# A change to a kernel

A Trainium2 kernel in Tile. Each change is traced through the code before it is run; then its result is given, and at the end why.

## The kernel

This version passes the check below. Parts that the changes do not touch are left out, as marked.

~~~python
import math
from contextlib import ExitStack
import concourse.bass as bass
import concourse.tile as tile
from concourse import mybir
from concourse.bass import ds, ts
from concourse.masks import make_identity
from concourse._compat import with_exitstack
F32 = mybir.dt.float32
I32 = mybir.dt.int32
F32R = mybir.dt.float32r
F8 = mybir.dt.float8e4
AF = mybir.ActivationFunctionType
ALU = mybir.AluOpType
P = 128
EPS = 1e-5
TINY = 2.0**-126
@with_exitstack
def retention_ffn_sandwich(
    ctx: ExitStack,
    tc: tile.TileContext,
    x: bass.AP,
# ... lines 23 to 37 left out
):
    nc = tc.nc
    NT, D = x.shape
    I = gate_w.shape[1]
    NC = D // P
    NI = I // P
    TB = 512
    NS = TB // P
    NB = NT // TB
    Q = 32
    NQ = P // Q
    const = ctx.enter_context(tc.tile_pool(name="const", bufs=1))
    wpool = ctx.enter_context(tc.tile_pool(name="weights", bufs=1))
    xpool = ctx.enter_context(tc.tile_pool(name="x", bufs=2 * NS))
    big = ctx.enter_context(tc.tile_pool(name="big", bufs=1))
    work = ctx.enter_context(tc.tile_pool(name="work", bufs=2))
    small = ctx.enter_context(tc.tile_pool(name="small", bufs=3))
    dram = ctx.enter_context(tc.tile_pool(name="dram", bufs=2 * NS, space=bass.MemoryType.DRAM))
    ps_a = ctx.enter_context(tc.tile_pool(name="ps_a", bufs=1, space=bass.MemoryType.PSUM))
    ps_f = ctx.enter_context(tc.tile_pool(name="ps_f", bufs=2, space=bass.MemoryType.PSUM))
    ps_d = ctx.enter_context(tc.tile_pool(name="ps_d", bufs=1, space=bass.MemoryType.PSUM))
    class InOrder:
        def __init__(self, engine):
            self.engine = engine
        def __getattr__(self, name):
            op = getattr(self.engine, name)
            return lambda *args, **kwargs: tc.keep_in_program_order(op(*args, **kwargs))
    pe, dve, act, pool, sp = (
        InOrder(e) for e in (nc.tensor, nc.vector, nc.scalar, nc.gpsimd, nc.sync)
    )
    def load_x(t, s, queues):
        xt = xpool.tile([P, D], F32, tag="x", name=f"x_{t}_{s}")
        w = D // len(queues)
        for h, queue in enumerate(queues):
            queue.dma_start(xt[:, ts(h, w)], x[ds(t * TB + s * P, P), ts(h, w)])
        return xt
    x_first = [load_x(0, s, [sp, act]) for s in range(NS)]
    def load_const(src, cols, name):
        t = const.tile([P, cols], F32, tag=name, name=name)
        act.dma_start(t, src)
        return t
    def load_square(src, name):
        w = wpool.tile([P, NC, D], F32, tag=name, name=name)
        v = src.rearrange("(c p) f -> p c f", p=P)
        for h in range(2):
            sp.dma_start(w[:, 2 * h : 2 * h + 2, :], v[:, 2 * h : 2 * h + 2, :])
        return w
    beta_sb = load_const(beta, NC, "beta_sb")
    wv_sb = load_square(wvT, "wv_sb")
    wq_sb = load_square(wqT, "wq_sb")
    gamma_sb = load_const(gamma, NC, "gamma_sb")
    lnb_sb = load_const(lnb, NC, "lnb_sb")
# ... lines 90 to 92 left out
    gate_sb = wpool.tile([P, NC, I], F32R, tag="gate_sb", name="gate_sb")
    up_sb = wpool.tile([P, NC, I], F32R, tag="up_sb", name="up_sb")
    down_sb = wpool.tile([P, NI, D], F32R, tag="down_sb", name="down_sb")
# ... lines 96 to 98 left out
    PW = 2 * NC * P
# ... lines 100 to 106 left out
    ident = const.tile([P, P], F32, tag="ident", name="ident")
    make_identity(nc, ident)
    mean_r = const.tile([P, P], F32R, tag="mean_r", name="mean_r")
    mean_w = mean_r.bitcast(F32)
    dve.memset(mean_w, 1.0 / D)
    eps_sb = const.tile([P, 1], F32, tag="eps_sb", name="eps_sb")
    dve.memset(eps_sb, EPS)
    neg_low = const.tile([P, 1], F32, tag="neg_low", name="neg_low")
    dve.memset(neg_low, -(2.0**-6))
    low_unit = const.tile([P, 1], F32, tag="low_unit", name="low_unit")
    dve.memset(low_unit, 1.5 * 2.0**14)
    neg_max = const.tile([P, 1], F32, tag="neg_max", name="neg_max")
    dve.memset(neg_max, -448.0)
    nhalf = const.tile([P, NS], F32, tag="nhalf", name="nhalf")
    dve.memset(nhalf, -0.5)
    carry = const.tile([P, NC], F32, tag="carry", name="carry")
    NF = 2 * NI
    over = const.tile([P, NF], F32, tag="over", name="over")
    total = const.tile([P, 1], F32, tag="total", name="total")
    lam = const.tile([P, NC], F32, tag="lam", name="lam")
    act.activation(lam[:, 0:1], eps_sb, AF.Exp)
    def decay():
        act.activation(lam, beta_sb, AF.Exp, scale=-math.log(2.0))
        dve.tensor_scalar(lam, lam, -1.0, 1.0, ALU.mult, ALU.add)
        dve.tensor_scalar(lam, lam, TINY, 1.0, ALU.max, ALU.min)
    def scratch(n):
        t = big.tile([P, 4, PW], F32, tag="x1n", name=f"scr_{n}", bufs=2)
        return [t[:, j, :] for j in range(4)]
    s0, s1 = scratch(0), scratch(1)
    s2 = work.tile([P, PW], F32, tag="xn", name="scr_2", bufs=1)
    NFIRST = 8
# ... lines 138 to 140 left out
    freed_by = [
        max((m for m in range(n) if places[n][0] in places[m]), default=None)
        for n in range(len(pieces))
    ]
    def as_dst(z, n):
        return z.rearrange("p (a b) -> p a b", a=pieces[n][0].shape[1])
    def load_piece(n):
        sp.dma_start(as_dst(parts[places[n][0]], n), pieces[n][1])
    def round_weights():
        def unit(n):
            w, c = (parts[k] for k in places[n])
            dve.tensor_scalar(c.bitcast(I32), w.bitcast(I32), 0x7F800000, None, ALU.bitwise_and)
            open_units.append((n, c))
        def finish(n):
            w, c = (parts[k] for k in places[n])
            if any(m == n for m, _ in open_units):
                units()
            dve.tensor_tensor(w, w, c, ALU.add)
            yield
            dve.tensor_tensor(pieces[n][0], as_dst(w, n), as_dst(c, n), ALU.subtract)
            for m in range(n + 1, len(pieces)):
                if freed_by[m] == n:
                    load_piece(m)
            yield
        unit(0)
        yield
        for n in range(len(pieces)):
            if n + 1 < len(pieces):
                unit(n + 1)
                yield
            yield from finish(n)
    open_units = []
    rounding = round_weights()
    def units():
        while open_units:
            _, c = open_units.pop(0)
            act.activation(c, c, AF.Relu, bias=neg_low)
            act.activation(c, c, AF.Identity, scale=1.5 * 2.0**20, bias=low_unit)
    def rounds(n, now=True):
        for _ in range(n):
            next(rounding, None)
            if now:
                units()
    def find_over():
        k = 0
        for j in range(4):
            for w in (gate_sb, up_sb, down_sb):
                v = w[:, ts(j, NI // 4), :] if w is down_sb else w[:, :, ts(j, I // 4)]
                for sign in (1.0, -1.0):
                    tag = "ret" if k >= 6 else "xn"
                    seen = work.tile(list(v.shape), F8, tag=tag, name=f"seen_{k}", bufs=2 if k >= 6 else 1)
                    act.activation(
                        seen, v.bitcast(F32), AF.Relu, bias=neg_max, scale=sign,
                        accum_out=over[:, k : k + 1], saturate=False,
                    )
                    k += 1
                    yield
    search = find_over()
    def pass_over():
        dve.reduce_sum(total, over, mybir.AxisListType.X)
        po = ps_tile("over_all")
        pe.matmul(po[:, :1], mean_w, total, start=True, stop=True)
        dve.tensor_scalar(total, po[:, :1], 3e38, 3e38, ALU.mult, ALU.mult)
        dve.tensor_scalar(total, total, 0.0, None, ALU.mult)
        dve.tensor_scalar(ds_sb, ds_sb, total, None, ALU.add)
    def stats(src, mv):
        st = small.tile([P, 6], F32, tag="st", name="st")
        dve.bn_stats(st, src)
        dve.bn_aggr(mv, st)
    def rstd_in_place(var, n):
        pool.tensor_scalar(var, var, EPS, 1.0, ALU.add, ALU.mult)
        pool.tensor_tensor(var, var, nhalf[:, :n], ALU.pow)
    def moments(src):
        mv = small.tile([P, 2], F32, tag="mv", name="mv")
        stats(src, mv)
        rstd_in_place(mv[:, 1:2], 1)
        return mv
    def center_scale(dst, src, mv):
        dve.tensor_scalar(dst, src, mv[:, 0:1], mv[:, 1:2], ALU.subtract, ALU.mult)
    def shift_scale(dst, src, mv):
        nb = small.tile([P, 1], F32, tag="nb", name="nb", bufs=1)
        act.activation(nb, mv[:, 0:1], AF.Identity, scale=-1.0)
        act.activation(nb, nb, AF.Identity, scale=mv[:, 1:2])
        act.activation(dst, src, AF.Identity, bias=nb, scale=mv[:, 1:2])
    def project(po, w, col, parts, tokens=slice(None)):
        out = po.rearrange("p (g j) -> p g j", j=Q) if len(parts[0].shape) == 4 else po
        for c in range(NC):
            for h, part in enumerate(parts):
                pe.matmul(
                    out[:, tokens], w[:, c, ts(col, P)], part[:, c, tokens],
                    start=(c == 0 and h == 0), stop=(c == NC - 1 and h == len(parts) - 1),
                )
    homes = {"pa0": ps_a, "pa1": ps_a, "pf": ps_f, "pd0": ps_d, "pd1": ps_d, "pd2": ps_d, "pd3": ps_d}
    pa_turn = [1]
    def ps_tile(name, home="pa"):
        if home == "pa":
            pa_turn[0] = 1 - pa_turn[0]
            home = f"pa{pa_turn[0]}"
        elif home[:2] == "pa":
            pa_turn[0] = int(home[2])
        return homes[home].tile([P, TB], F32, tag=home, name=name)
    def turn(src, name, home="pa"):
        pt = ps_tile(name, home).rearrange("p (c j) -> p c j", c=NC)
        for c in range(NC):
            pe.transpose(pt[:, c, :], src[:, ts(c, P)], ident)
        return pt
    def turn_by_blocks(dst, src, tag, name):
        t = work.tile([P, NQ, NC, Q], F32, tag=tag, name=name)
        dve.transpose(t, src.rearrange("p (c a i) -> p a c i", c=NC, a=NQ))
        m = dram.tile([P, NQ, NC, Q], F32, tag="turn", name=f"m{name}", bufs=2)
        for b in range(NQ):
            sp.dma_start(
                m[:, b].rearrange("(a i) c j -> i a (c j)", a=NQ),
                t[ts(b, Q)].rearrange("i a c j -> i a (c j)"),
            )
        sp.dma_start(dst, m)
    FAST = 3
    H = TB // 2
    order = [("v", j) for j in (1, 6, 2, 7, 4, 5, 3)]
    order += [("q", j) for j in (1, 6, 2, 7, 4, 5, 3)]
    order += [("g", j) for j in (1, 2, 6, 7, 4, 5, 3)]
    banks = {"v": {1: 0, 6: 1, 5: 0}, "q": {1: 1, 6: 0, 5: 1}, "g": {1: 0, 6: 0, 5: 1}}
    squares = {"v": (wvT, wv_sb), "q": (wqT, wq_sb), "g": (wgT, lambda: wg_sb)}
    operands = {}
    def weight_sums():
        for k, (src, w) in squares.items():
            w = w() if callable(w) else w
            v = src.rearrange("(c p) f -> p c f", p=P)
            a11, a12, a21, a22 = (w[:, i : i + 2, o : o + H] for o in (0, H) for i in (0, 2))
            operands[k] = {1: v[:, 0:2, 0:H], 2: v[:, 2:4, 0:H], 4: v[:, 2:4, H:D]}
            done = {}
            for j, x, y, op in (
                (5, a21, a22, ALU.add), (6, 5, a11, ALU.subtract),
                (7, a11, a21, ALU.subtract), (3, a12, 6, ALU.subtract),
            ):
                t = work.tile([P, D], F32, tag="tok", name=f"sum_{k}{j}", bufs=4)
                done[j] = t.rearrange("p (c f) -> p c f", c=2)
                x, y = (done[o] if isinstance(o, int) else o for o in (x, y))
                dve.tensor_tensor(done[j], x, y, op)
                operands[k][j] = dram.tile([P, 2, H], F32, tag=f"sum_{k}{j}", name=f"dsum_{k}{j}", bufs=1)
                sp.dma_start(operands[k][j], done[j])
                yield
    sums = weight_sums()
    RING = 4
    total_products = len(order) * (NB - FAST)
    fetched = [0]
    def fetch_weights():
        n = fetched[0]
        if n < total_products:
            k, j = order[n % len(order)]
            sp.dma_start(w_ring[:, n % RING], operands[k][j])
            fetched[0] += 1
    class Retention:
        def __init__(self, t, xt=None):
            self.t = t
            self.xt = xt or [load_x(t, s, [sp]) for s in range(NS)]
            self.mv = small.tile([P, NS, 2], F32, tag="mv4", name=f"mv4_{t}", bufs=2)
            self.pv, self.pq, self.pg, self.ret, self.g = {}, {}, {}, {}, {}
            self.po, self.mvo, self.x1n, self.ptx, self.kept = {}, {}, {}, {}, {}
            self.center = shift_scale if t < 2 else center_scale
            self.fast = t >= FAST
            self.made = 0
        def stats(self, s):
            stats(self.xt[s], self.mv[:, s, :])
        def rstd(self, s=None):
            if s is None:
                rstd_in_place(self.mv[:, :, 1], NS)
            else:
                rstd_in_place(self.mv[:, s, 1:2], 1)
        def new_xnT(self):
            self.xnT = big.tile([P, TB // Q, NC, Q], F32, tag="xnT", name=f"xnT_{self.t}")
            self.by_chunk = self.xnT.rearrange("p g c j -> p c g j")
        def shift(self):
            mean, rstd = self.mv[:, :, 0], self.mv[:, :, 1]
            pool.tensor_scalar(mean, mean, -1.0, 1.0, ALU.mult, ALU.mult)
            pool.tensor_tensor(mean, mean, rstd, ALU.mult)
        def norm_x(self, s, shifted=False):
            if self.t < 3:
                xn = work.tile([P, D], F32, tag="tok", name=f"xn_{self.t}_{s}", bufs=4)
            else:
                self.pair = work.tile([P, 2, D], F32, tag="xn", name=f"xn_{self.t}_{s}", bufs=1)
                xn = self.pair[:, 0, :]
            if shifted:
                mean, rstd = self.mv[:, s, 0:1], self.mv[:, s, 1:2]
                act.activation(xn, self.xt[s], AF.Identity, bias=mean, scale=rstd)
            else:
                center_scale(xn, self.xt[s], self.mv[:, s, :])
            self.x1n[s] = xn
        def turn_x(self, s, home="pa"):
            self.ptx[s] = turn(self.x1n.pop(s), f"ptx_{self.t}_{s}", home)
        def keep_x(self, s, copy=act.copy):
            copy(self.by_chunk[:, :, ts(s, NQ)], self.ptx.pop(s).rearrange("p c (b j) -> p c b j", j=Q))
        def send_x(self, s):
            if s == 0:
                self.m = dram.tile([TB, D], F32, tag="turn_x", name=f"mx_{self.t}", bufs=2)
            if self.t < 3:
                sq = work.tile([P, D], F32, tag="ret", name=f"xs_{self.t}_{s}")
            else:
                sq = self.pair[:, 1, :]
            dve.transpose(
                sq.rearrange("p (a c j) -> p a c j", a=NQ, c=NC),
                self.x1n.pop(s).rearrange("p (c a i) -> p a c i", c=NC, a=NQ),
            )
            sp.dma_start(self.m[ts(s, P), :], sq)
        def fetch_x(self):
            for a in range(NQ):
                sp.dma_start(
                    self.xnT[ts(a, Q)].rearrange("p g c j -> p g (c j)"),
                    self.m[:, ts(a, P)].rearrange("(g i) f -> i g f", i=Q),
                )
        def input_sums(self, *which):
            x = self.by_chunk
            b11, b12, b21, b22 = (
                x[:, i : i + 2, g : g + TB // Q // 2, :] for i in (0, 2) for g in (0, TB // Q // 2)
            )
            ts_ = [t_sums[:, k].rearrange("p c (g j) -> p c g j", j=Q) for k in range(4)]
            self.right = {1: b11, 2: b21, 3: b22, 5: ts_[0], 6: ts_[1], 7: ts_[2], 4: ts_[3]}
            ops = {1: (ts_[0], b12, b11), 2: (ts_[1], b22, ts_[0]), 3: (ts_[2], b22, b12), 4: (ts_[3], b21, ts_[1])}
            for k in which:
                dst, x, y = ops[k]
                pool.tensor_tensor(dst, x, y, ALU.subtract)
        def products(self, n=1):
            for _ in range(n):
                self.product()
        def product(self):
            k, j = order[self.made]
            n = (self.t - FAST) * len(order) + self.made
            self.made += 1
            w = w_ring[:, n % RING]
            if j in (1, 6, 5):
                bank = ps_tile(f"p{k}{j}_{self.t}", f"pa{banks[k][j]}").rearrange("p (c f) -> p c f", c=2)
                if j == 6:
                    self.bank_b = bank
                else:
                    self.bank_a = bank
            bank = self.bank_b if j in (6, 7, 4) else self.bank_a
            for o in range(2):
                out_ = bank[:, o]
                if len(self.right[j].shape) == 4:
                    out_ = out_.rearrange("p (g j) -> p g j", j=Q)
                for c in range(2):
                    pe.matmul(
                        out_, w[:, c, ts(o, P)], self.right[j][:, c],
                        start=(j in (1, 6, 5) and o == 0 and c == 0), stop=True,
                        skip_group_check=True,
                    )
            fetch_weights()
            c12, p1, s167 = (mids[:, m] for m in (1, 2, 3))
            if j == 1:
                act.copy(p1, bank)
            elif j == 6:
                dve.tensor_tensor(c12, bank, p1, ALU.add)
            elif j == 7:
                dve.tensor_tensor(s167, bank, p1, ALU.add)
            elif j == 2:
                self.take(k, 0, 0, bank)
            elif j == 4:
                dve.tensor_tensor(p1, bank, p1, ALU.add)
                self.take(k, 1, 0, p1)
            elif j == 5:
                dve.tensor_tensor(s167, bank, s167, ALU.add)
                self.take(k, 1, 1, s167)
            else:
                dve.tensor_tensor(c12, bank, c12, ALU.add)
                self.take(k, 0, 1, c12)
        def take(self, k, o, h, src):
            if k == "v":
                if o == h == 0:
                    self.y = big.tile([P, NC, TB], F32, tag="y", name=f"y_{self.t}")
                first = (self.t * TB) % seq == 0
                for c in (2 * o, 2 * o + 1):
# ... lines 412 to 415 left out
                    dve.tensor_tensor_scan(
                        self.y[:, c, ts(h, H)], lam[:, c : c + 1].to_broadcast([P, H]),
                        src[:, c - 2 * o], start, ALU.mult, ALU.add,
                    )
                if h:
                    dve.tensor_copy(carry[:, ts(o, 2)], self.y[:, ts(o, 2), TB - 1])
            elif k == "q":
                y = self.y[:, ts(o, 2), ts(h, H)]
                dve.tensor_tensor(y, src, y, ALU.mult)
                if o == h == 0:
                    self.sum = work.tile([P, TB], F32, tag="rstd", name=f"ysum_{self.t}", bufs=1)
                to = self.sum[:, ts(h, H)]
                if o == h:
                    pool.tensor_tensor(to, y[:, 0], y[:, 1], ALU.add)
                else:
                    pool.tensor_tensor(to, to, y[:, 0], ALU.add)
                    pool.tensor_tensor(to, to, y[:, 1], ALU.add)
            else:
                act.activation(mids[:, 2 * o + h], src, AF.Silu)
        def v(self, c, home="pa", tokens=slice(None)):
            if c not in self.pv:
                self.pv[c] = ps_tile(f"pv_{self.t}_{c}", home)
            project(self.pv[c], wv_sb, c, [self.by_chunk], tokens)
        def scan(self, c):
            home = big if self.t == 1 and c > 1 else work
            tag, bufs = ("fuse", 3) if home is big else ("ret", 2)
            self.ret[c] = ret = home.tile([P, TB], F32, tag=tag, name=f"ret_{self.t}_{c}", bufs=bufs)
            first = (self.t * TB) % seq == 0
            dve.tensor_tensor_scan(
                ret,
                lam[:, c : c + 1].to_broadcast([P, TB]),
                self.pv.pop(c),
                0.0 if first else carry[:, c : c + 1],
                ALU.mult,
                ALU.add,
            )
            dve.tensor_copy(carry[:, c : c + 1], ret[:, TB - 1 : TB])
        def q(self, c, home="pa", tokens=slice(None)):
            if c not in self.pq:
                self.pq[c] = ps_tile(f"pq_{self.t}_{c}", home)
            project(self.pq[c], wq_sb, c, [self.by_chunk], tokens)
        def y_of(self, c):
            if c == 0:
                self.y = big.tile([P, NC, TB], F32, tag="y", name=f"y_{self.t}")
                self.sum = work.tile([P, TB], F32, tag="rstd", name=f"ysum_{self.t}", bufs=1)
            y = self.y
            dve.tensor_tensor(y[:, c, :], self.pq.pop(c), self.ret.pop(c), ALU.mult)
            if c == 1:
                pool.tensor_tensor(self.sum, y[:, 0, :], y[:, 1, :], ALU.add)
            elif c > 1:
                pool.tensor_tensor(self.sum, self.sum, y[:, c, :], ALU.add)
        def halves(self):
            self.hi, self.lo = (
                work.tile([P, TB], F32R, tag="ret", name=f"half_{self.t}") for _ in range(2)
            )
            act.copy(self.hi, self.sum)
            dve.tensor_tensor(self.lo, self.sum, self.hi, ALU.subtract)
        def average(self, dst):
            if self.t == 0:
                pe.matmul(dst, mean_w, self.sum, start=True, stop=True)
            else:
                pe.matmul(dst, mean_r, self.hi, start=True, stop=False)
                pe.matmul(dst, mean_r, self.lo, start=False, stop=True)
        def mean(self):
            self.mu = ps_tile(f"mu_{self.t}", "pa1" if self.fast else "pa")
            self.average(self.mu)
        def center_y(self):
            y = self.y
            self.sum = work.tile([P, TB], F32, tag="rstd", name=f"sqsum_{self.t}", bufs=1)
            for c in range(NC):
                dve.tensor_tensor(y[:, c, :], y[:, c, :], self.mu, ALU.subtract)
                if c == 0:
                    act.activation(self.sum, y[:, 0, :], AF.Square)
                else:
                    sq = work.tile([P, TB], F32, tag="ret", name=f"sq_{self.t}_{c}")
                    act.activation(sq, y[:, c, :], AF.Square)
                    pool.tensor_tensor(self.sum, self.sum, sq, ALU.add)
        def var(self):
            var = ps_tile(f"var_{self.t}", "pa1" if self.fast else "pa")
            self.average(var)
            self.sum = work.tile([P, TB], F32, tag="rstd", name=f"rstd_{self.t}", bufs=1)
            act.activation(self.sum, var, AF.Sqrt, bias=eps_sb)
        def rstd_y(self):
            dve.reciprocal(self.sum, self.sum)
        def gate(self, c, home="pa"):
            self.pg[c] = ps_tile(f"pg_{self.t}_{c}", home)
            project(self.pg[c], wg_sb, c, [self.by_chunk])
        def silu(self, c):
            home = big if self.t == 0 and c == 3 else work
            tag = "fuse" if home is big else "sg"
            self.g[c] = home.tile([P, TB], F32, tag=tag, name=f"g_{self.t}_{c}", bufs=3)
            act.activation(self.g[c], self.pg.pop(c), AF.Silu)
        def g_of(self, c, home="pa"):
            self.gate(c, home)
            self.silu(c)
        def scale_y(self, c):
            y = self.y
            dve.scalar_tensor_tensor(
                y[:, c, :], y[:, c, :], gamma_sb[:, c : c + 1], self.sum, ALU.mult, ALU.mult
            )
        def gate_y(self, c):
            y = self.y[:, c, :]
            if self.fast:
                y = y.rearrange("p (h f) -> p h f", h=2)
                g = mids[:, 2 * (c // 2) : 2 * (c // 2) + 2, c % 2, :]
            else:
                g = self.g.pop(c)
            dve.scalar_tensor_tensor(y, y, lnb_sb[:, c : c + 1], g, ALU.add, ALU.mult)
        def z(self, c):
            self.scale_y(c)
            self.gate_y(c)
        def o(self, s, home="pa"):
            self.po[s] = ps_tile(f"po_{self.t}_{s}", home)
            for c in range(NC):
                pe.matmul(
                    self.po[s], self.y[:, c, ts(s, P)], wo_sb[:, c, :],
                    start=(c == 0), stop=(c == NC - 1),
                )
        def o_moments(self, s):
            self.mvo[s] = moments(self.po[s])
        def x1_of(self, s):
            self.x1n[s] = work.tile([P, D], F32, tag="tok", name=f"x1n_{self.t}_{s}", bufs=4)
            self.center(self.x1n[s], self.po.pop(s), self.mvo[s])
            pool.tensor_tensor(self.xt[s], self.xt[s], self.x1n[s], ALU.add)
            self.kept[s] = dram.tile([P, D], F32, tag="kept", name=f"kept_{self.t}_{s}")
            sp.dma_start(self.kept[s], self.xt[s])
        def x1_moments(self, s):
            self.mvo[s] = moments(self.xt[s])
        def x1n_of(self, s):
            self.center(self.x1n[s], self.xt[s], self.mvo.pop(s))
        def new_x1nT(self):
            self.x1nT = big.tile(
                [P, 2, NC, TB], F32R, tag="x1n", name=f"x1nT_{self.t}", bufs=2
            )
            self.pt = {}
        def turn_x1n(self, s, home="pa"):
            self.pt[s] = turn(self.x1n.pop(s), f"pt1_{self.t}_{s}", home)
        def move_x1n(self, s):
            x1n = self.x1n.pop(s)
            dst = x1n.rearrange("p (b c j) -> p b c j", b=NQ, c=NC)
            turn_by_blocks(dst, x1n, "ret", f"xs1_{self.t}_{s}")
            self.pt[s] = dst.rearrange("p b c j -> p c b j")
        def part(self, h, s):
            part = self.x1nT[:, h, :, ts(s, P)]
            if len(self.pt[s].shape) == 4:
                part = part.rearrange("p c (b j) -> p c b j", j=Q)
            return part
        def upper_of(self, s):
            act.copy(self.part(0, s), self.pt[s])
        def rest_of(self, s):
            dve.tensor_tensor(self.part(1, s), self.pt[s], self.part(0, s), ALU.subtract)
            self.pt.pop(s)
    class Ffn:
        def __init__(self, a):
            self.t, self.kept = a.t, a.kept
            self.parts = [a.x1nT[:, 0], a.x1nT[:, 1]]
            self.f, self.g = {}, {}
            self.last = self.t == NB - 1
            self.lag = 4 if self.last else 2
            if self.last:
                self.more = [
                    big.tile([P, 2, 2, TB], F32R, tag=tag, name=f"more_{tag}") for tag in ("xnT", "y")
                ]
        def gate(self, i):
            pg = ps_f.tile([P, TB], F32, tag="pf", name=f"pfg_{self.t}_{i}")
            project(pg, gate_sb, i, self.parts)
            self.g[i] = work.tile([P, TB], F32, tag="sg", name=f"gate_{self.t}_{i}", bufs=3)
            act.activation(self.g[i], pg, AF.Silu, scale=gs_sb[:, i : i + 1])
        def up(self, i):
            self.pu = ps_f.tile([P, TB], F32, tag="pf", name=f"pfu_{self.t}_{i}")
            project(self.pu, up_sb, i, self.parts)
        def fuse(self, i):
            g = self.g[i]
            dve.scalar_tensor_tensor(g, self.pu, us_sb[:, i : i + 1], g, ALU.mult, ALU.mult)
            k = i % 7
            if self.last and k > 2:
                f = self.more[(k - 3) // 2][:, (k - 3) % 2, :, :]
            else:
                f = big.tile([P, 2, TB], F32R, tag="fuse", name=f"fuse_{self.t}_{i}", bufs=3)
            act.copy(f[:, 0, :], g)
            self.f[i] = f
        def rest(self, i):
            f = self.f[i]
            dve.tensor_tensor(f[:, 1, :], self.g.pop(i), f[:, 0, :], ALU.subtract)
        def sums(self):
            self.pds = [ps_tile(f"pd_{self.t}_{s}", f"pd{s}") for s in range(NS)]
        def down(self, i, tokens=None):
            f = self.f[i]
            for s in range(NS) if tokens is None else tokens:
                for h in range(2):
                    pe.matmul(
                        self.pds[s], f[:, h, ts(s, P)], down_sb[:, i, :],
                        start=(i == 0 and h == 0), stop=(i == NI - 1 and h == 1),
                    )
        def fetch(self):
            self.x1 = []
            for s in range(NS):
                x1 = xpool.tile([P, D], F32, tag="x", name=f"x1_{self.t}_{s}")
                sp.dma_start(x1, self.kept[s])
                self.x1.append(x1)
            self.d = [None] * NS
            self.mv = small.tile([P, NS, 2], F32, tag="mv4", name=f"mvd_{self.t}", bufs=2)
        def scale(self, s):
            self.d[s] = work.tile([P, D], F32, tag="tok", name=f"d_{self.t}_{s}", bufs=4)
            dve.tensor_tensor(self.d[s], self.pds[s], ds_sb, ALU.mult)
        def stats(self, s):
            stats(self.d[s], self.mv[:, s, :])
        def rstd(self, s=None):
            if s is None:
                rstd_in_place(self.mv[:, :, 1], NS)
            else:
                rstd_in_place(self.mv[:, s, 1:2], 1)
        def shift(self):
            mean, rstd = self.mv[:, :, 0], self.mv[:, :, 1]
            pool.tensor_scalar(mean, mean, -1.0, 1.0, ALU.mult, ALU.mult)
            pool.tensor_tensor(mean, mean, rstd, ALU.mult)
        def norm_shifted(self, s):
            mean, rstd = self.mv[:, s, 0:1], self.mv[:, s, 1:2]
            act.activation(self.d[s], self.d[s], AF.Identity, bias=mean, scale=rstd)
        def rstd_by_root(self, s):
            var = self.mv[:, s, 1:2]
            act.activation(var, var, AF.Sqrt, bias=eps_sb)
            dve.reciprocal(var, var)
        def norm(self, s, center=center_scale):
            center(self.d[s], self.d[s], self.mv[:, s, :])
        def add(self, s, engine=pool):
            if engine is dve and s == NS - 1:
                return self.add_halves(s)
            engine.tensor_tensor(self.d[s], self.d[s], self.x1[s], ALU.add)
            if self.t == 0:
                late[s] = dram.tile([P, D], F32, tag="late", name=f"late_{s}", bufs=NS)
                sp.dma_start(late[s], self.d[s])
            else:
                self.store(s)
        def add_halves(self, s):
            for h, queue in enumerate((sp, act)):
                cols = ts(h, D // 2)
                dve.tensor_tensor(self.d[s][:, cols], self.d[s][:, cols], self.x1[s][:, cols], ALU.add)
                queue.dma_start(out[ds(self.t * TB + s * P, P), cols], self.d[s][:, cols])
        def store(self, s):
            sp.dma_start(out[ds(self.t * TB + s * P, P), :], self.d[s])
    late = {}
    def fetch_late():
        for s in range(NS):
            d = work.tile([P, D], F32, tag="tok", name=f"late_{s}", bufs=4)
            sp.dma_start(d, late[s])
            late[s] = d
    def store_late():
        for s in range(NS):
            act.activation(late[s], late[s], AF.Identity, bias=total)
            sp.dma_start(out[ds(s * P, P), :], late[s])
    def warm(n):
        for _ in range(n):
            pe.matmul(idle, mean_w, mean_w, start=True, stop=True)
    idle = ps_d.tile([P, P], F32, tag="pd0", name="idle")
    for n in range(4):
        load_piece(n)
    wg_sb = load_square(wgT, "wg_sb")
    a = Retention(0, x_first)
    a.new_xnT()
    warm(14)
    early, later = slice(0, TB // Q // 2), slice(TB // Q // 2, TB // Q)
    a.stats(0)
    a.rstd(0)
    for s in range(NS):
        if s + 1 < NS:
            a.stats(s + 1)
            a.rstd(s + 1)
        a.norm_x(s)
        a.turn_x(s)
        a.keep_x(s)
# ... lines 687 to 696 left out
    a.v(0, "pf", later)
    a.scan(0)
    rounds(2)
    a.v(1, "pf", later)
    a.scan(1)
    a.q(0)
    a.y_of(0)
    rounds(2)
    a.q(1)
    a.y_of(1)
    rounds(2)
    a.v(2, "pf")
    a.scan(2)
    rounds(2)
    a.q(2)
    a.y_of(2)
    rounds(2)
    a.v(3, "pf")
    a.scan(3)
    rounds(1)
    b.stats(0)
    a.q(3)
    a.y_of(3)
    for s in range(1, NS):
        b.stats(s)
    b.rstd()
    b.shift()
    a.g_of(0, "pf")
    a.mean()
    a.center_y()
    a.g_of(1, "pf")
    for s in range(NS):
        b.norm_x(s, True)
    rounds(6, now=False)
    a.gate(2, "pf")
    b.new_xnT()
# ... lines 733 to 748 left out
    b.v(1, "pf")
    b.scan(0)
    b.v(2)
    b.scan(1)
    rounds(3)
    b.v(3, "pf")
    b.scan(2)
    rounds(1)
    b.scan(3)
    a.o(0, "pd0")
    a.o_moments(0)
    rounds(1)
    a.x1_of(0)
    a.o(1, "pd1")
# ... lines 763 to 789 left out
    a.rest_of(1)
    b.y_of(0)
    a.rest_of(2)
    rounds(3, now=False)
    a.turn_x1n(3)
    a.upper_of(3)
    b.q(2, "pd0", early)
    units()
    a.rest_of(3)
    b.y_of(1)
    look = [2, 2, 2, 0, 1, 3, 3, 3, 2, 2, 2, 2]
    l = None
    for t in range(NB):
        f, n = Ffn(a), None
        fast = b is not None and b.fast
        for i in range(NI):
            if t > 0 and (t > 1 or i):
                (f if i else l).rest((i - 1) % NI)
            if t == 0 and i == 0:
                n = Retention(2)
                rounds(3, now=False)
            if l and i == 0:
                l.fetch()
            if l and i == 2:
                for s in range(NS if b else NS // 2):
                    l.scale(s)
            if l and not b and i == 3:
                for s in range(NS // 2, NS):
                    l.scale(s)
            if l and b and not fast and i == 3:
                l.norm(0)
                l.add(0)
                l.norm(1)
                l.add(1)
            if l and not b and i in (6, 7):
                for s in range(2 * i - 12, 2 * i - 10):
                    l.norm(s)
                    l.add(s)
            if fast and i == 3:
                l.stats(3)
                l.rstd()
                l.shift()
            if n and i == 6 and t > 0:
                n.stats(2)
                n.stats(3)
                n.rstd()
                if n.fast:
                    n.shift()
            if b and not fast and i == 5:
                b.z(0)
            if b and i >= 8:
                b.x1_moments(i - 8)
            f.gate(i)
            if t == 0 and i in (5, 6):
                n.norm_x(2 * i - 10, True)
                n.norm_x(2 * i - 9, True)
            for _ in range(look[i] // 2 if t == 1 else 0):
                next(search)
            if fast and i in (0, 1, 2, 3, 4, 5, 6):
                b.product()
            if fast and i == 2:
                l.stats(0)
            if fast and i == 4:
                l.norm_shifted(2)
                l.norm_shifted(3)
            if fast and i == 6:
                b.gate_y(2)
                b.gate_y(3)
            if b and t == 0 and i < 2:
                b.q(i + 2, tokens=slice(None) if i else later)
                b.y_of(i + 2)
            if b and not fast and t > 0 and i < 3:
                b.v(i + 1)
                b.scan(i + 1)
            if l and b and not fast and i == 2:
                l.stats(0)
                l.stats(1)
            if b and not fast and i == 3:
                b.halves()
                units()
                if t == 0:
                    rounds(3, now=False)
                b.g_of(0)
                b.mean()
                b.center_y()
                if t == 0:
                    n.stats(3)
                    n.rstd()
                    n.shift()
            if b and not fast and i == 4:
                b.halves()
                if t == 0:
                    rounds(3, now=False)
                b.g_of(1)
                b.var()
            if b and not fast and i == 5:
                b.g_of(2)
                b.z(1)
            if b and not fast and i == 6:
                b.g_of(3)
                b.z(2)
                if t == 0:
                    b.z(3)
            if b and 7 <= i <= 10:
                b.o(i - 7)
            if b and i == 8:
                b.new_x1nT()
            if b and i >= 8:
                b.x1n_of(i - 8)
            if b and 8 <= i < 11:
                b.move_x1n(i - 8)
            if b and i >= 9:
                b.upper_of(i - 9)
            if b and 7 <= i <= 10:
                b.o_moments(i - 7)
            if n and n.fast and i == 11:
                n.input_sums(1, 2)
            units()
            f.up(i)
            f.fuse(i)
            if b and not fast and i == 4:
                b.rstd_y()
            if n and i == 11:
                if n.fast:
                    n.products(2)
                else:
                    n.v(0)
                    n.scan(0)
                b.turn_x1n(3, "pf")
                b.upper_of(3)
            if fast and i < 6:
                b.product()
            if fast and i == 2:
                l.stats(1)
            if fast and i == 3:
                b.halves()
                l.norm_shifted(0)
                l.norm_shifted(1)
                l.add(0)
# ... lines 929 to 939 left out
            if t == 0:
                if i < 8 and i != 3:
                    rounds(3, now=False)
                f.rest(i)
                if i < 3:
                    n.stats(i)
            for _ in range((look[i] + 1) // 2 if t == 1 else 0):
                next(search)
            if l and b and not fast and i == 2:
                l.stats(2)
                l.stats(3)
                l.rstd()
            if l and not b and i in (4, 5):
                l.stats(2 * i - 8)
                l.stats(2 * i - 7)
                if i == 5:
                    l.rstd()
            if l and b and not fast and i == 3:
                l.norm(2)
                l.add(2)
                l.norm(3)
                l.add(3)
            if b and not fast and t > 0 and i < 3:
                b.q(i + 1)
                b.y_of(i + 1)
            if b and not fast and i == 6 and t > 0:
                b.z(3)
            if n and i == 5 and t == 1:
                n.stats(0)
                n.stats(1)
            if n and i == 6:
                n.new_xnT()
            if b and 7 <= i <= 10:
                b.x1_of(i - 7)
            if b and i >= 9:
                b.rest_of(i - 9)
            if n and t > 0 and 6 <= i <= 9:
                n.norm_x(i - 6, n.fast)
                n.send_x(i - 6)
            if t == 0 and i in (5, 6):
                n.send_x(2 * i - 10)
                n.send_x(2 * i - 9)
            if n and i == (9 if t else 7):
                n.fetch_x()
            if b and n and i == 11:
                b.rest_of(3)
            if n and i == 11:
                if n.fast:
                    n.product()
                    n.input_sums(3, 4)
                else:
                    n.q(0)
                    n.y_of(0)
            if i == f.lag:
                f.sums()
            if f.lag <= i < (NI if b else NI - 1):
                f.down(i - f.lag)
            elif l and i < 2 and (b or i == 0):
                l.down(NI - 2 + i if b else NI - 1)
            if b and not n and i == 11:
                b.turn_x1n(3)
                b.upper_of(3)
                b.rest_of(3)
                f.down(NI - 2)
            if fast and i < 3:
                b.product()
            if fast and i == 2:
                l.stats(2)
            if fast and i == 3:
                b.mean()
                b.center_y()
            if fast and i == 4:
                b.product()
                b.var()
                b.rstd_y()
            if n and n.fast and i == 11:
                n.product()
            if n and t > 1 and i == 5:
                n.stats(0)
                n.stats(1)
            if t == 1 and i < 2:
                for _ in range(6):
                    next(sums, None)
            if t == 1 and i == 6:
                t_sums = wpool.tile([P, 4, 2, H], F32, tag="wv_sb", name="t_sums")
                w_ring = wpool.tile([P, RING, 2, H], F32, tag="wq_sb", name="w_ring")
                mids = wpool.tile([P, 4, 2, H], F32, tag="wg_sb", name="mids")
                for _ in range(RING):
                    fetch_weights()
            if b and i == 4 and 0 < t < NB - 2:
                n = Retention(t + 2)
            if t == 2 and i == 1:
                pass_over()
            if t == 2 and i == 4:
                fetch_late()
            if t == 2 and i == 5:
                store_late()
        l, a, b = f, b, n
    l.fetch()
# ... lines 1039 to 1050 left out
    for s in range(NS):
        l.scale(s)
        l.stats(s)
        l.rstd_by_root(s)
        if s < NS - 1:
            l.norm(s, shift_scale)
    for s in range(NS - 1):
        l.add(s, dve)
    l.norm(3)
    l.add(3, dve)
def kernel(**inputs):
# ... lines 1062 to 1064 left out
    def given(name):
        return _np.asarray(inputs[name])
    def by_partition(a):
        return a.reshape(-1, P).T
    x = given("L0_attn_x")
    B, L, D = x.shape
    beta = given("L0_attn_beta")
    laid = {
        "x": x.reshape(B * L, D),
        "wqT": given("L0_attn_Wq").T,
        "wvT": given("L0_attn_Wv").T,
        "woT": given("L0_attn_Wo").T,
        "wgT": given("L0_attn_Wg").T,
        "gamma": by_partition(given("L0_attn_ln_gamma")),
        "lnb": by_partition(given("L0_attn_ln_beta")),
# ... lines 1080 to 1086 left out
    }
    nc = _bacc.Bacc("TRN2", target_bir_lowering=False, num_devices=1)
    arrays, args = {}, []
    for name, a in laid.items():
        a = _np.ascontiguousarray(a)
        arrays[f"in_{name}"] = a
        args.append(nc.dram_tensor(f"in_{name}", a.shape, mybir.dt.from_np(a.dtype), kind="ExternalInput").ap())
    out = nc.dram_tensor("out_0", (B * L, D), F32, kind="ExternalOutput").ap()
    with tile.TileContext(nc) as tc:
        retention_ffn_sandwich(tc, *args, out, L)
    r = _run(nc, [arrays], core_ids=[0])
    return r.results[0]["out_0"].reshape(B, L, D)
~~~

## The check

Each version is built for the chip and then run in the instruction-level simulator with its race detector on. The run must end, and the outputs must be finite and agree with the reference within bounds. A version can fail by a data race, a semaphore race, a deadlock, NaN or inf, wrong values, a read of memory that it has not written, or a refusal by the build. The simulator fills memory that was never written with NaN and refuses most reads of bytes that still belong to an earlier tile. Tile gives a tile its slot at its first write; tiles of one tag take their slots in the order in which the code first writes them, while other ready work may be reordered; a deadlock over slots is found when the kernel is built.

## Change 1, to the kernel above

~~~diff
--- before.py
+++ after.py
@@ -198,11 +198,15 @@
     search = find_over()
     def pass_over():
         dve.reduce_sum(total, over, mybir.AxisListType.X)
+        yield
         po = ps_tile("over_all")
         pe.matmul(po[:, :1], mean_w, total, start=True, stop=True)
+        yield
         dve.tensor_scalar(total, po[:, :1], 3e38, 3e38, ALU.mult, ALU.mult)
         dve.tensor_scalar(total, total, 0.0, None, ALU.mult)
         dve.tensor_scalar(ds_sb, ds_sb, total, None, ALU.add)
+        yield
+    passing = pass_over()
     def stats(src, mv):
         st = small.tile([P, 6], F32, tag="st", name="st")
         dve.bn_stats(st, src)
@@ -254,33 +258,33 @@
                 t[ts(b, Q)].rearrange("i a c j -> i a (c j)"),
             )
         sp.dma_start(dst, m)
-    FAST = 3
+    FAST = 2
     H = TB // 2
     order = [("v", j) for j in (1, 6, 2, 7, 4, 5, 3)]
     order += [("q", j) for j in (1, 6, 2, 7, 4, 5, 3)]
     order += [("g", j) for j in (1, 2, 6, 7, 4, 5, 3)]
     banks = {"v": {1: 0, 6: 1, 5: 0}, "q": {1: 1, 6: 0, 5: 1}, "g": {1: 0, 6: 0, 5: 1}}
-    squares = {"v": (wvT, wv_sb), "q": (wqT, wq_sb), "g": (wgT, lambda: wg_sb)}
+    squares = {"v": (wvT, wv_sb), "q": (wqT, wq_sb)}
     operands = {}
-    def weight_sums():
-        for k, (src, w) in squares.items():
-            w = w() if callable(w) else w
-            v = src.rearrange("(c p) f -> p c f", p=P)
-            a11, a12, a21, a22 = (w[:, i : i + 2, o : o + H] for o in (0, H) for i in (0, 2))
-            operands[k] = {1: v[:, 0:2, 0:H], 2: v[:, 2:4, 0:H], 4: v[:, 2:4, H:D]}
-            done = {}
-            for j, x, y, op in (
-                (5, a21, a22, ALU.add), (6, 5, a11, ALU.subtract),
-                (7, a11, a21, ALU.subtract), (3, a12, 6, ALU.subtract),
-            ):
-                t = work.tile([P, D], F32, tag="tok", name=f"sum_{k}{j}", bufs=4)
-                done[j] = t.rearrange("p (c f) -> p c f", c=2)
-                x, y = (done[o] if isinstance(o, int) else o for o in (x, y))
-                dve.tensor_tensor(done[j], x, y, op)
-                operands[k][j] = dram.tile([P, 2, H], F32, tag=f"sum_{k}{j}", name=f"dsum_{k}{j}", bufs=1)
-                sp.dma_start(operands[k][j], done[j])
-                yield
-    sums = weight_sums()
+    def weight_sums(k):
+        src, w = squares[k]
+        v = src.rearrange("(c p) f -> p c f", p=P)
+        a11, a12, a21, a22 = (w[:, i : i + 2, o : o + H] for o in (0, H) for i in (0, 2))
+        operands[k] = {1: v[:, 0:2, 0:H], 2: v[:, 2:4, 0:H], 4: v[:, 2:4, H:D]}
+        done = {}
+        for j, x, y, op in (
+            (5, a21, a22, ALU.add), (6, 5, a11, ALU.subtract),
+            (7, a11, a21, ALU.subtract), (3, a12, 6, ALU.subtract),
+        ):
+            t = work.tile([P, D], F32, tag="tok", name=f"sum_{k}{j}", bufs=4)
+            done[j] = t.rearrange("p (c f) -> p c f", c=2)
+            x, y = (done[o] if isinstance(o, int) else o for o in (x, y))
+            pool.tensor_tensor(done[j], x, y, op)
+        return done
+    def keep_sums(k, done):
+        for j, t in done.items():
+            operands[k][j] = dram.tile([P, 2, H], F32, tag=f"sum_{k}{j}", name=f"dsum_{k}{j}", bufs=1)
+            sp.dma_start(operands[k][j], t)
     RING = 4
     total_products = len(order) * (NB - FAST)
     fetched = [0]
@@ -671,6 +675,7 @@
     for n in range(4):
         load_piece(n)
     wg_sb = load_square(wgT, "wg_sb")
+    squares["g"] = wgT, wg_sb
     a = Retention(0, x_first)
     a.new_xnT()
     warm(14)
@@ -816,11 +821,6 @@
             if l and not b and i == 3:
                 for s in range(NS // 2, NS):
                     l.scale(s)
-            if l and b and not fast and i == 3:
-                l.norm(0)
-                l.add(0)
-                l.norm(1)
-                l.add(1)
             if l and not b and i in (6, 7):
                 for s in range(2 * i - 12, 2 * i - 10):
                     l.norm(s)
@@ -833,8 +833,7 @@
                 n.stats(2)
                 n.stats(3)
                 n.rstd()
-                if n.fast:
-                    n.shift()
+                n.shift()
             if b and not fast and i == 5:
                 b.z(0)
             if b and i >= 8:
@@ -847,6 +846,8 @@
                 next(search)
             if fast and i in (0, 1, 2, 3, 4, 5, 6):
                 b.product()
+            if t == 2 and i == 1:
+                next(passing)
             if fast and i == 2:
                 l.stats(0)
             if fast and i == 4:
@@ -858,28 +859,22 @@
             if b and t == 0 and i < 2:
                 b.q(i + 2, tokens=slice(None) if i else later)
                 b.y_of(i + 2)
-            if b and not fast and t > 0 and i < 3:
-                b.v(i + 1)
-                b.scan(i + 1)
-            if l and b and not fast and i == 2:
-                l.stats(0)
-                l.stats(1)
+            if t == 0 and i < 3:
+                k = "vqg"[i]
+                done = weight_sums(k)
             if b and not fast and i == 3:
                 b.halves()
                 units()
-                if t == 0:
-                    rounds(3, now=False)
+                rounds(3, now=False)
                 b.g_of(0)
                 b.mean()
                 b.center_y()
-                if t == 0:
-                    n.stats(3)
-                    n.rstd()
-                    n.shift()
+                n.stats(3)
+                n.rstd()
+                n.shift()
             if b and not fast and i == 4:
                 b.halves()
-                if t == 0:
-                    rounds(3, now=False)
+                rounds(3, now=False)
                 b.g_of(1)
                 b.var()
             if b and not fast and i == 5:
@@ -888,8 +883,7 @@
             if b and not fast and i == 6:
                 b.g_of(3)
                 b.z(2)
-                if t == 0:
-                    b.z(3)
+                b.z(3)
             if b and 7 <= i <= 10:
                 b.o(i - 7)
             if b and i == 8:
@@ -902,23 +896,21 @@
                 b.upper_of(i - 9)
             if b and 7 <= i <= 10:
                 b.o_moments(i - 7)
-            if n and n.fast and i == 11:
-                n.input_sums(1, 2)
+            if n and i == 11:
+                n.input_sums(2)
             units()
             f.up(i)
             f.fuse(i)
-            if b and not fast and i == 4:
+            if t == 0 and i == 4:
                 b.rstd_y()
             if n and i == 11:
-                if n.fast:
-                    n.products(2)
-                else:
-                    n.v(0)
-                    n.scan(0)
+                n.products(2)
                 b.turn_x1n(3, "pf")
                 b.upper_of(3)
             if fast and i < 6:
                 b.product()
+            if t == 2 and i == 1:
+                next(passing)
             if fast and i == 2:
                 l.stats(1)
             if fast and i == 3:
@@ -945,28 +937,11 @@
                     n.stats(i)
             for _ in range((look[i] + 1) // 2 if t == 1 else 0):
                 next(search)
-            if l and b and not fast and i == 2:
-                l.stats(2)
-                l.stats(3)
-                l.rstd()
             if l and not b and i in (4, 5):
                 l.stats(2 * i - 8)
                 l.stats(2 * i - 7)
                 if i == 5:
                     l.rstd()
-            if l and b and not fast and i == 3:
-                l.norm(2)
-                l.add(2)
-                l.norm(3)
-                l.add(3)
-            if b and not fast and t > 0 and i < 3:
-                b.q(i + 1)
-                b.y_of(i + 1)
-            if b and not fast and i == 6 and t > 0:
-                b.z(3)
-            if n and i == 5 and t == 1:
-                n.stats(0)
-                n.stats(1)
             if n and i == 6:
                 n.new_xnT()
             if b and 7 <= i <= 10:
@@ -974,7 +949,7 @@
             if b and i >= 9:
                 b.rest_of(i - 9)
             if n and t > 0 and 6 <= i <= 9:
-                n.norm_x(i - 6, n.fast)
+                n.norm_x(i - 6, True)
                 n.send_x(i - 6)
             if t == 0 and i in (5, 6):
                 n.send_x(2 * i - 10)
@@ -984,12 +959,8 @@
             if b and n and i == 11:
                 b.rest_of(3)
             if n and i == 11:
-                if n.fast:
-                    n.product()
-                    n.input_sums(3, 4)
-                else:
-                    n.q(0)
-                    n.y_of(0)
+                n.product()
+                n.input_sums(3, 4)
             if i == f.lag:
                 f.sums()
             if f.lag <= i < (NI if b else NI - 1):
@@ -1012,15 +983,16 @@
                 b.product()
                 b.var()
                 b.rstd_y()
-            if n and n.fast and i == 11:
+            if n and i == 10:
+                n.input_sums(1)
+            if n and i == 11:
                 n.product()
+            if t == 0 and i < 3:
+                keep_sums(k, done)
             if n and t > 1 and i == 5:
                 n.stats(0)
                 n.stats(1)
-            if t == 1 and i < 2:
-                for _ in range(6):
-                    next(sums, None)
-            if t == 1 and i == 6:
+            if t == 0 and i == 7:
                 t_sums = wpool.tile([P, 4, 2, H], F32, tag="wv_sb", name="t_sums")
                 w_ring = wpool.tile([P, RING, 2, H], F32, tag="wq_sb", name="w_ring")
                 mids = wpool.tile([P, 4, 2, H], F32, tag="wg_sb", name="mids")
@@ -1028,8 +1000,8 @@
                     fetch_weights()
             if b and i == 4 and 0 < t < NB - 2:
                 n = Retention(t + 2)
-            if t == 2 and i == 1:
-                pass_over()
+            if t == 2 and i == 0:
+                next(passing)
             if t == 2 and i == 4:
                 fetch_late()
             if t == 2 and i == 5:
~~~

### Trace

1. The hunks, in order.
 - `pass_over` becomes a generator of three stages: the reduction; the `ps_tile("over_all")` and its matmul; then three DVE ops, of which the first reads `po`. `passing` holds it.
 - `FAST` goes from 3 to 2. Thus Retention(2) becomes fast, and `total_products` and `n` in `product` shift.
 - `weight_sums(k)` runs one matrix on Pool into four `tok` tiles. `keep_sums` sends them to DRAM. `squares["g"]` is set after `wg_sb` is loaded.
 - The non-fast branches for t > 0 go: `l.norm`/`l.add`, `l.stats`, `b.v`/`b.scan`, `b.q`/`b.y_of`, `b.z(3)`, and `n.stats(0)`, `n.stats(1)` at t == 1.
 - `n.shift()` and `norm_x(..., True)` become unconditional.
 - `next(passing)` appears at t == 2: at the end of i == 0, after the first product of i == 1, and after the second product of i == 1.
 - `input_sums(1)` moves to i == 10. `products(2)` and two `product()` calls at i == 11 now run for every `n`.
 - `t_sums`, `w_ring`, `mids` move to t == 0, i == 7, on the tags `wv_sb`, `wq_sb`, `wg_sb`.

2. Weight sums: do four `tok` slots suffice? At t = 0, i = 0 the v sums 5, 6, 7, 3 take all four. Sum 6 reads 5 and sum 3 reads 6, both live. `keep_sums("v", done)` at the end of i = 0 is their last read, so at i = 1 the q sums wait only on those DMAs, emitted earlier. The other `tok` users printed are earlier (the x1n tiles, the last turned by `a.turn_x1n(3)` before the loop) or later (`n.norm_x` at i = 5). Pool operands are fp32 in SBUF, which Pool can reach. This closes.

3. Do `t_sums`, `w_ring`, `mids` overwrite weights still wanted? Each weight tile is 4 x 512 words per partition and each new tile 4 x 2 x 256, also 2048 words, so the slots match. `wv_sb` is last read by the v sums at i = 0, `wq_sb` by `b.q(3)` and the q sums at i = 1, `wg_sb` by `b.g_of(3)` at i = 6. New tiles are first written from i = 7 on. The ring's first four fetches are v1, v6, v2, v7; `dsum_v6` and `dsum_v7` were written at i = 0. Nothing is wrong here.

4. Product count. For a fast `b`, `n` made 2 + 1 + 1 = 4 at i == 11. The next trip gives 7 (i = 0..6), 6 (i < 6), 3 (i < 3), 1 (i == 4), together 17. 4 + 17 = 21 = `len(order)`. Retention(2) starts at n = (2 - 2) * 21 = 0, as the ring does.

5. Input sums. Product 6 uses `ts_[1]`, from op 2, which needs `ts_[0]` from op 1 at i == 10. `fetch_x` precedes it, at i == 7 for t = 0 and i == 9 otherwise. Product 7 uses `ts_[2]`, written by `input_sums(3, 4)` before the final `n.product()`. The order holds. The carry start in `take` lies partly in left-out lines.

6. `passing` and the PSUM tags. Which bank does `over_all` get, and who takes it next? At t = 2 `b` is Retention(3), made at t = 1 and fast. Its `made` is 4 after i == 11 of t = 1. At t = 2, i = 0 three products bring it to 7: v4, v5, v3. At i = 1:
 - the first `b.product()` is `order[7]` = ("q", 1); `banks["q"][1]` = 1, so tag `pa1`, and `pa_turn[0]` = 1;
 - the second `next(passing)` calls `ps_tile("over_all")` with home "pa": `pa_turn[0] = 1 - pa_turn[0]` = 0, so tag `pa0`. The matmul writes it;
 - `f.up(1)` and `f.fuse(1)` use `pf`, not `pa0`;
 - `if fast and i < 6: b.product()` is `order[8]` = ("q", 6); `banks["q"][6]` = 0, so tag `pa0`;
 - only then does the third `next(passing)` emit `dve.tensor_scalar(total, po[:, :1], 3e38, 3e38, ...)`.

7. `ps_a` has `bufs=1`, so `pa0` is one slot. Can q6 take it while `over_all` is unread? Its first matmul needs the release of `over_all`, which depends on every accessor, the later `tensor_scalar` included. Could DVE run that read early? For j == 6 `product` emits `dve.tensor_tensor(c12, bank, p1, ALU.add)`, reading q6's bank, before the `tensor_scalar`. Both go through `dve = InOrder(nc.vector)`, whose calls pass through `tc.keep_in_program_order`. The cycle is: q6's matmul waits for the release of `over_all`; that waits for `tensor_scalar`; that stands behind the `c12` add on DVE; that waits for q6's matmul. No reordering breaks it. In the earlier form `pass_over()` ran whole, its read emitted before any next `pa` tile.

8. Does t == 2 have a fast `b`? It needs 1 < NB - 2, so NB of at least 4. The left-out `given` shapes do not show NB, but the previous `FAST = 3` with its ring fetches, and `b.fast` itself, are of use only with Retention(3).

9. The removed stats. `n` at t = 1 is Retention(3), created at the end of i == 4. The `t == 1` call of `n.stats(0)`, `n.stats(1)` is deleted; the remaining one demands `t > 1`. At t = 1, i == 6 come `n.stats(2)`, `n.stats(3)`, then `n.rstd()`, which reads `self.mv[:, :, 1]` for all four. Columns 0 and 1 of that tile have no printed writer, unless left-out lines 929 to 939 hold one. This is a second fault, a read of unwritten or old bytes, but it shows only when the simulator runs.

10. Ranking. The slot cycle of steps 6 and 7 holds on every schedule, and such a cycle is found while the kernel is built. The missing statistics would come later, at simulation. The forecast is a deadlock over the single `pa0` slot between `over_all` and the q6 product of block 3.

Verdict before the run: it deadlocks (chance of passing: 3 in 100).

### Result

The version deadlocked.

~~~text
DeadlockException: Deadlock detected!
Tile pq6_3_2428 (needed by I-2429, InstMatmult from kernel.py::64) is waiting for a slot of tag 'pa0' of pool 'ps_a' (bufs=1); all of that tag's slots are held by over_all_2414.
If the tiles on a line above must be live at the same time, raise bufs= for their tag or give some of them another tag.
  line 1067, in kernel: with tile.TileContext(nc) as tc:
~~~

## Trying a fix

Steps 6 and 7 found this fault: `pq6_3_2428` waits for the one slot of `pa0` while `over_all_2414` holds it. A repair must emit the reading stage before that product. Step 9's missing statistics are mended too: `n.stats(0)` and `n.stats(1)` must also run at t = 1.

~~~diff
--- before.py
+++ after.py
@@ -908,8 +908,8 @@
                 b.turn_x1n(3, "pf")
                 b.upper_of(3)
+            if t == 2 and i == 1:
+                next(passing)
             if fast and i < 6:
                 b.product()
-            if t == 2 and i == 1:
-                next(passing)
             if fast and i == 2:
                 l.stats(1)
@@ -990,5 +990,5 @@
             if t == 0 and i < 3:
                 keep_sums(k, done)
-            if n and t > 1 and i == 5:
+            if n and t > 0 and i == 5:
                 n.stats(0)
                 n.stats(1)
~~~

The reads of `over_all` now precede the `c12` add on DVE, so `pa0` is released before q6 needs it, and q1 stays on `pa1`. Block 3 gets all four statistics before `n.rstd()`. The remaining risk is a fault in the newly fast block 2 that the deadlock hid: the `ret` slots shared by `seen` and `halves` at t = 1, or left-out lines. No cycle shows there in the printed code, so a pass is likely. Chance of passing: 85 in 100.

The patched version passed the check.

The run confirms that the build finishes and every value agrees; the patched version was not run on a chip. The first hunk cures the cycle but gives up having q6 written between the matmul and its read; `f.up(1)` and `f.fuse(1)` stay between. "A repair must emit the reading stage before that product" is too strong: `ps_tile("over_all", "pf")` would also keep it off `pa0`. No run tested the second hunk alone.

## Why change 1 failed

A single-slot PSUM tile is released only by its last access, so a later tile of its tag must have no reader ahead of that access on an engine kept in program order. Here the `c12` add of q6 stood ahead of the `tensor_scalar`. The rule comes from `bufs=1` on `ps_a` and `tc.keep_in_program_order` in the `dve` wrapper. Before the change `pass_over()` ran whole, its read written before any later `pa` tile.

On a chip. The build stops while the instructions are being ordered, so no program exists and nothing reaches a chip.

The trace in hindsight. The forecast was right. Steps 6 and 7 decided it, and their product counts agree with the code. Step 5 rested partly on left-out lines, and step 9 allowed for them. The message settles step 8's doubt, since `pq6_3` shows that block 3 is fast at t == 2. Step 9's second fault was never reached, since the build had stopped; the patched version answers it by changing `t > 1` to `t > 0` in the `n.stats` condition, but no run shows what the missing statistics alone would have done.

To carry over. When a helper that takes a single-slot PSUM tile is split into stages, compute which tag it gets and list every tile of that tag written between its first write and its last read. If such a tile's own reader, or another instruction that waits for that tile, precedes that read on an engine kept in program order, the build deadlocks.
